# A change to a kernel

A Trainium2 kernel in raw Bass. Each change is traced through the code before it is run; then its result is given, and at the end why.

## The inputs

From the reference program:

~~~python
kernel_name = 'mk_gnn_resnorm_d4_gnn_r8_4f521a'
~~~

The reference program's inputs, by name, type and shape:

~~~text
x: float32 [12500, 64]
src: int32 [200000]
dst: int32 [200000]
edge_attr_16: float32 [200000, 16]
edge_attr_64: float32 [200000, 64]
L0_gnn_W_edge: float32 [16, 1]
L0_gnn_b_edge: float32 [1]
L0_gnn_W_node: float32 [64, 64]
L0_gnn_b_node: float32 [64]
L1_gnn_W_filter: float32 [64, 192]
L1_gnn_b_filter: float32 [64]
L1_gnn_gamma_filter: float32 [64]
L1_gnn_beta_filter: float32 [64]
L1_gnn_W_core: float32 [64, 192]
L1_gnn_b_core: float32 [64]
L1_gnn_gamma_core: float32 [64]
L1_gnn_beta_core: float32 [64]
L2_gnn_W: float32 [64, 64]
L2_gnn_a: float32 [128]
L3_gnn_W1: float32 [64, 64]
L3_gnn_b1: float32 [64]
L3_gnn_W2: float32 [64, 64]
L3_gnn_b2: float32 [64]
~~~

## The kernel

This version passes the check below. Parts that the changes do not touch are left out, as marked.

~~~python
from collections import namedtuple
from contextlib import ExitStack
import concourse.bass as bass
from concourse import mybir
ALU = mybir.AluOpType
ACT = mybir.ActivationFunctionType
AX = mybir.AxisListType
F32 = mybir.dt.float32
BF16 = mybir.dt.bfloat16
I32 = mybir.dt.int32
P = 128
N = 12500
E = 200000
D = 64
K16 = 16
W = -(-N // P)
NP = W * P
FULL_W = N // P
TAIL_N = N - FULL_W * P
T = -(-E // P)
FULL_T = E // P
HALF = E - FULL_T * P
TB = -(-T // P)
TAIL_T = FULL_T - (TB - 1) * P
G = 8
PAIR = 2 * G
S = -(-(T + W - 1) // P) * P
SB = S // P
ITER = S // PAIR
SPAD = S + 2 * PAIR
CHUNKS_S = 4
CH = S // CHUNKS_S
NOWHERE = 1 << 20
TRASH = NP
SROWS = NP + P
# ... lines 36 to 41 stand in the diff
D1 = D + 1
D2 = D + 2
D3 = 3 * D
# ... lines 45 to 51 stand in the diff
    with ExitStack() as ctx:
        def sb(name, shape, dt=F32):
            return ctx.enter_context(nc.sbuf_tensor(name, shape, dt))
        def sem(name):
            return ctx.enter_context(nc.semaphore(name))
        def dram(name, shape, dt=F32):
            return nc.dram_tensor(name, shape, dt, kind="Internal").ap()
        lane_tab = [dram(f"lane_tab{k}", (SROWS, D1)) for k in range(LANES)]
        src_tab = dram("src_tab", (NP, 2 * D))
# ... lines 61 to 67 stand in the diff
        tab = sb("tab", [P, W, 2 * D])
        aux = sb("aux", [P, W, D1])
        src_s = sb("src_s", [P, SPAD])
        dst_s = sb("dst_s", [P, SPAD])
        gate_s = sb("gate_s", [P, SPAD])
        valid_s = sb("valid_s", [P, SPAD])
        place_s = sb("place_s", [3 * 32 + 1, SPAD], I32)
        win_s, row_s, rel_s, rel2_s = (place_s[k * 32:k * 32 + 1, :] for k in range(4))
        buf_a = sb("buf_a", [P, 2, G, 2 * D])
        buf_b = sb("buf_b", [P, 2, G, 2 * D])
        buf_c = sb("buf_c", [P, 2, G, 2 * D])
# ... lines 79 to 85 stand in the diff
        idx = sb("idx", [P, RING, G], I32)
        idxf = sb("idxf", [P, 2, G])
# ... lines 88 to 95 stand in the diff
        zero_b = sb("zero_b", [P, P], BF16)
        below = sb("below", [P, P])
        ids = sb("ids", [P, TB])
        zeros = sb("zeros", [P, ZEROS])
        trash = sb("trash", [P, 1])
        ones = sb("ones", [P, P])
        key = sb("key", [P, TB])
        last_i = sb("last_i", [P, TB], I32)
        t_col = sb("t_col", [P, TB])
# ... lines 105 to 109 left out
        bias3 = sb("bias3", [P, 2, D])
# ... lines 111 to 121 stand in the diff
        g_hot = buf_a[:, 0, :, :].rearrange("p u f -> p (u f)").bitcast(BF16).rearrange("p (b u f) -> p b u f", b=2, u=G)
        g_sum = [buf_d[:, k, :, 0:D] for k in range(2)]
        att_ring = aux_flat[:, 2 * G * P:2 * G * P + RING * G * D2].rearrange("p (q u f) -> p q u f", q=RING, u=G)
        att_rows = [att_ring[:, q, :, :] for q in range(RING)]
        sq = aux_flat[:, G * P:3 * G * P].rearrange("p (b u f) -> p b u f", b=2, u=G)
        ea_s = aux_flat[:, 3 * G * P:5 * G * P].rearrange("p (q u f) -> p q u f", q=4, u=G)
        acc_flat = acc_w[:, :, :].rearrange("p a b -> p (a b)")
# ... lines 129 to 135 left out
        tab_flat = tab[:, :, :].rearrange("p a b -> p (a b)")
        hot2 = tab[:, 8 * G:10 * G, :].rearrange("p (b u) f -> p b u f", b=2)
# ... lines 138 to 147 stand in the diff
        ps = ctx.enter_context(nc.psum_tensor("ps", [P, 8, 512], F32))
        lb_both = ps[:, 4:6, :].rearrange("p c (v f) -> p (c v) f", f=P)
        def region(k, n):
            return ps[:, k // 4, (k % 4) * P:(k % 4) * P + n]
        ps_flat = ps[:, :, :].rearrange("p a b -> p (a b)")
        def regions(bank, n):
            return ps[:, bank:bank + 2, :].rearrange("p c (k f) -> p (c k) f", f=P)[:, :, 0:n]
# ... lines 155 to 158 left out
        src_f = buf_c[:, :, :, :].rearrange("p a b c -> p (a b) c")[:, 0:TB, :]
        dst_f = buf_d[:, :, :, :].rearrange("p a b c -> p (a b) c")[:, 0:TB, :]
        gate_t = aux[:, :, :].rearrange("p a b -> p (a b)")[:, 0:TB * P].rearrange("p (b e) -> p b e", e=P)
        t_row = aux[:, :, :].rearrange("p a b -> p (a b)")[:, TB * P:TB * P + S]
# ... lines 163 to 165 left out
        step_f = acc_flat[:, S:2 * S]
# ... lines 167 to 174 left out
        stage = buf_a[:, :, :, :].rearrange("p a b c -> p (a b) c")
        NAMES = [
# ... lines 177 to 276 left out
            "l1b_messages",
# ... lines 278 to 310 stand in the diff
            "split_rest",
# ... lines 312 to 332 left out
        y_in = [s.l1b_y_in0, s.l1b_y_in1, s.l1b_y_in2, s.l1b_y_in3]
# ... lines 334 to 341 stand in the diff
            return ap.to_broadcast(shape)
        def step_slice(t, g):
            return t[:, bass.ds(g * G, G)]
        def step_col(t, g, u):
            return t[:, bass.ds(g * G + u, 1)]
# ... lines 347 to 352 stand in the diff
            _, v = nc.values_load_multi_w_load_instructions(
                table[:, bass.ds(g * G, 1)], engines=(engine,), min_val=0, max_val=top,
                skip_runtime_bounds_check_because="the table's entries are clamped to it")
            return v[0]
        def one_hot(engine, to, g):
            return engine.tensor_tensor(to, bc(iota[:, :].unsqueeze(1), [P, G, P]),
                                        bc(step_slice(dst_s, g).unsqueeze(2), [P, G, P]), ALU.is_equal)
        def window(t, w, n, start=0):
            return t[:, bass.ds(w, 1), start:start + n].rearrange("p a b -> p (a b)")
# ... lines 362 to 370 left out
        def _(sp):
# ... lines 372 to 412 left out
                    load_ea(6 + 3 * half + b, 3 * half + b, (s.ea_loaded1, s.ea_loaded2)[half])
# ... lines 414 to 419 stand in the diff
            for k, to in ((0, acc[:, :, :]), (1, aux[:, :, :]), (2, tab_l)):
                sp.dma_start(to, lane_rows(k)).then_inc(lane_in[k], 16)
# ... lines 422 to 471 left out
            with sp.Fori(0, ITER // 2 - 1) as i:
                for q in range(4):
                    g = i * 4 + q
# ... lines 475 to 496 stand in the diff
                    sp.dma_start(gcn_tab[k].rearrange("(p w) f -> p w f", p=P)[:, start:end, :],
                                 tab_b[:, start:end, :, :].rearrange("p w r f -> p w (r f)")).then_inc(s.gcn_stored, 16)
            for k, (start, end) in enumerate(OUT_PARTS):
                full = min(end, FULL_W)
                sp.wait_ge(s.result_ready, k + 1)
                sp.dma_start(out[start * P:full * P, :].rearrange("(w p) f -> p w f", p=P), x_n[:, start:full, :]).then_inc(s.result_stored, 16)
# ... lines 503 to 505 left out
        def _(pool):
# ... lines 507 to 509 left out
            pool.iota(step_i, [[1, S]], base=0, channel_multiplier=0).then_inc(s.iotas_made, 1)
            pool.iota(scr_i[:, 0:TB], [[P, TB]], base=0, channel_multiplier=1).then_inc(s.iotas_made, 1)
            pool.memset(x_n[:, FULL_W, :], 0.0).then_inc(s.x_clean, 1)
            pool.wait_ge(s.zeros_made, 1)
            runs = SROWS * D1 // P // ZEROS
# ... lines 515 to 520 stand in the diff
                    pool.wait_ge(s.l0_sums_copied, g + 3)
                    pool.sem_inc(s.passed, 1)
                    for u in range(G):
                        k = u % LANES
                        pool.wait_ge(fill[k], i * 64 + (16 + 32 * b + 16 * (u // LANES)))
                        pool.sem_inc(s.l0_landed if u == LANES - 1 else s.passed, 1)
                        pool.indirect_dma_start(lane_tab[k][:, :], bass.IndirectOffsetOnAxis(ap=idx[:, b, u:u + 1], axis=0),
                                                rows[:, b, u, 0:D1], None, compute_op=ALU.add).then_inc(fill[k], 16)
# ... lines 529 to 548 stand in the diff
            gathers(gcn_tab[1], g_rows, s.g1_indices, s.g1_rows_used)
        @block.scalar
        def _(act):
# ... lines 552 to 562 left out
            def node_copies(base, view):
                def x_copy(c, k):
                    act.activation(xs[k], view[:, bass.ds(c * WPC, WPC), :], ACT.Copy).then_inc(s.node_xs, 1)
                def xt_copy(c, k):
                    act.wait_ge(s.node_xt, c + (base + 1))
                    act.wait_ge(s.node_products, c + (base + 1))
                    act.activation(xt[k], ps[0:D, 2 * k:2 * k + 2, :].rearrange("p a b -> p (a b)")[:, 0:WPC * P],
                                   ACT.Copy).then_inc(s.node_xt_copied, 1)
                for k in range(2):
                    x_copy(k, k)
                with act.Fori(0, CHUNKS // 2 - 1) as i:
                    for k in range(2):
                        xt_copy(i * 2 + k, k)
# ... lines 576 to 581 stand in the diff
                act.wait_ge(s.l0_gates, g + 1)
                act.activation(buf_d[:, b, :, :], regions(2 * b, P), ACT.Copy).then_inc(s.l0_gates_copied, 1)
# ... lines 584 to 595 left out
# ... lines 596 to 610 stand in the diff
            indices(s.l1_indices)
            def l1_copies(g, b):
                act.wait_ge(s.l1_transposed, g + 1)
                act.activation(buf_d[:, b, :, :].rearrange("p u f -> p (u f)"), ps[:, b, :].bitcast(BF16), ACT.Copy)
                act.activation(buf_a[:, b, 0:4, :].rearrange("p u f -> p (u f)"), ps[:, 2 + b, :], ACT.Copy).then_inc(s.l1_trans_copied, 1)
# ... lines 616 to 651 left out
# ... lines 652 to 684 stand in the diff
            std(4)
            def split_parts(conv):
                for part in range(3):
                    for h, (start, end) in enumerate(OUT_PARTS):
                        act.wait_ge(s.split_rest, conv * 6 + 2 * part + h + 1)
# ... lines 690 to 696 stand in the diff
                    next_indices(i, q, s.g0_indices, 2)
# ... lines 698 to 700 left out
            act.wait_ge(s.g0_indices, RING * (TURNS + 1))
# ... lines 702 to 709 left out
        def _(pe):
# ... lines 711 to 734 left out
            for c in range(CHUNKS_S):
                blocks = blocks_of(c)
                pe.wait_ge(s.selected, c + 1)
                for k, t in enumerate((src_f, dst_f, gate_t)):
# ... lines 739 to 744 stand in the diff
                    pe.wait_ge(s.node_xs, c + (base + 1))
                    for w in range(WPC):
# ... lines 747 to 838 left out
            def add_group(left, right, g, bank, n):
                for c in range(2):
                    pe.matmul(ps[:, bank + c, :].rearrange("p (k f) -> p k f", f=P)[:, :, 0:n], zero_b[:, :],
                              bc(ident_b[:, 0:n].unsqueeze(1), [P, 4, n]), start=True, stop=False, skip_group_check=True)
                rel = load8(mybir.EngineType.PE, rel_s, g, (G - 1) * P)
                for u in range(G):
                    last = pe.matmul(ps_flat[:, bass.ds(rel[u] + bank * 512, n)], left[:, u, :], right[:, u, 0:n],
                                     start=False, stop=True, skip_group_check=True)
                return last
# ... lines 848 to 894 left out
            for k in range(4):
# ... lines 896 to 948 stand in the diff
# ... lines 949 to 952 left out
        def _(dve):
            count = [0]
            def link(ins):
                count[0] += 1
                ins.then_inc(s.dve_done, 1)
                dve.wait_ge(s.dve_done, count[0])
# ... lines 959 to 1019 left out
            link(dve.tensor_scalar(row_s[:, 0:S], t_row[32:33, :], float(P), float(E - P), ALU.mult, ALU.min))
            link(dve.tensor_scalar(junk, w_row, float(W - 1), float(P), ALU.min, ALU.mult))
# ... lines 1022 to 1030 stand in the diff
                at = slice(c * CH, (c + 1) * CH)
# ... lines 1032 to 1055 left out
            def to_tab0(c, k):
                for k0, k1 in ((0, 4), (4, 7)):
                    last = dve.tensor_tensor(tab[:, bass.ds(c * WPC + k0, k1 - k0), 0:D], products(4, k0, k1, k)[:, :, 0:D],
# ... lines 1059 to 1080 left out
                    def chain(ins):
                        nonlocal k
                        k += 1
                        ins.then_inc(s.l0_chain, 1)
                        dve.wait_ge(s.l0_chain, i * (2 * KL0) + (b * KL0 + k))
# ... lines 1086 to 1192 left out
            def add_windows(g, bank, w0, n, order):
                a = acc_w[:, bass.ds(w0, G), 0:n]
                dve.wait_ge(order, g + 1)
                return dve.tensor_tensor(a, a, regions(bank, n), ALU.add).then_inc(order, 1)
# ... lines 1197 to 1227 left out
            for k in range(3):
# ... lines 1229 to 1235 stand in the diff
            def to_att_tab(c, k):
                dve.wait_ge(s.stage_free, c + (CHUNKS + 1))
                for k0, k1 in ((0, 4), (4, 7)):
                    pr = products(4, k0, k1, k)
                    to = stage[:, WPC * k + k0:WPC * k + k1, :]
# ... lines 1241 to 1243 left out
                last_stage.then_inc(s.stage_full, 1)
# ... lines 1245 to 1345 stand in the diff
            dinv = mx[:, :]
            dve.tensor_scalar(col_a[:, :], deg[:, :], 1.0, None, ALU.max).then_inc(s.norm_var, 1)
# ... lines 1348 to 1361 left out
            def to_acc(c, k, conv):
                for k0, k1 in ((0, 4), (4, 7)):
                    last = dve.tensor_tensor(acc[:, bass.ds(c * WPC + k0, k1 - k0), 0:D], products(4, k0, k1, k)[:, :, 0:D],
# ... lines 1365 to 1423 left out
~~~

## The check

Each version is built for the chip and then run in the instruction-level simulator with its race detector on. The run must end, and the outputs must be finite and agree with the reference within bounds. A version can fail by a data race, a semaphore race, a deadlock, NaN or inf, wrong values, a read of memory that it has not written, or a refusal by the build. The simulator fills memory that was never written with NaN and refuses most reads of bytes that still belong to an earlier tile. The race detector takes semaphore waits and drains, with what follows from them, as order. Queue order serves between TensorE's matmuls and transposes, except in the row-tile case below; on another engine it does not order a compute instruction's write after an earlier compute instruction's read, whatever the distance. It also counts as data races, when nothing orders them, two engines on one PSUM bank and 32-partition quadrant, reads included; two matmuls from different row tiles of one tiling mode into one bank and quadrant; and two Pool instructions in which different Q7 cores both read or both write the same 16 partitions, the cores being counted from each operand's start partition. A wait on an engine's compute instruction covers its earlier compute instructions. Most reads of SBUF or PSUM bytes last written under another tensor's name are refused, padding included.

## Change 1, to the kernel above

~~~diff
--- before.py
+++ after.py
@@ -36,6 +36,11 @@
 LANES = 4
 RING = 4
 TURNS = S // G // RING
+TT = -(-T // (G * RING))
+T8 = TT * RING * G
+HT = T8 + G
+TREG = 1700
+TPOS = P * 195 * 10
 WPC = 7
 CHUNKS = W // WPC
 OUT_PARTS = ((0, W // 2), (W // 2, W))
@@ -45,7 +50,7 @@
 ZEROS = 195
 BIG = 2.0 ** 100
 EPS = 1e-5
-assert TURNS * RING * G == S and SPAD == S + RING * G and SB == TB and CHUNKS * WPC == W and CHUNKS % 2 == 0 and ITER % 2 == 0 and ITER * PAIR == S and CH <= 512 and SROWS * D1 // P % ZEROS == 0
+assert TPOS >= (S + W) * P and 7 * TREG <= 2 * W * D and TREG >= SPAD and TURNS * RING * G == S and SPAD == S + RING * G and SB == TB and CHUNKS * WPC == W and CHUNKS % 2 == 0 and ITER % 2 == 0 and ITER * PAIR == S and CH <= 512 and SROWS * D1 // P % ZEROS == 0
 def build(nc, x, src, dst, ea16, ea64, w_edge, b_edge, w_node, b_node,
           w_filter, b_filter, gamma_f, beta_f, w_core, b_core, gamma_c, beta_c,
           w_att, a_att, w1, b1, w2, b2, out):
@@ -61,7 +66,9 @@
         att_tab = dram("att_tab", (NP, D2))
         gcn_tab = [dram(f"gcn_tab{k}", (NP, D3), BF16) for k in range(2)]
         y_stash = dram("y_stash", (2 * ITER, P, G * 2 * D))
-        h_stash = dram("h_stash", (2 * ITER, P, G * D2))
+        h_stash = dram("h_stash", (P, HT, D2))
+        t_first_tab = dram("t_first_tab", (TPOS, 1))
+        weight_tab = dram("weight_tab", (P, S))
         x_n = sb("x_n", [P, W, D])
         acc_w = sb("acc_w", [P, W + G, D1])
         acc = acc_w[:, 0:W, :]
@@ -79,7 +86,6 @@
         buf_d = sb("buf_d", [P, 2, G, 2 * D])
         rows = sb("rows", [P, 2, G, D2])
         sums = sb("sums", [P, W, 2])
-        sums_b = sb("sums_b", [P, W, 6], BF16)
         mx = sb("mx", [P, W])
         col_a = sb("col_a", [P, W])
         col_b = sb("col_b", [P, W])
@@ -88,8 +94,6 @@
         srcg = sb("srcg", [P, 2, G])
         dup = sb("dup", [P, 2, G])
         tmp_c = sb("tmp_c", [P, 4, G])
-        ex = sb("ex", [P, 2, G])
-        target = sb("target", [P, 2, G, 2])
         iota = sb("iota", [P, P])
         ident = sb("ident", [P, P])
         ident_b = sb("ident_b", [P, P], BF16)
@@ -111,11 +115,11 @@
         we_bc = sb("we_bc", [P, K16])
         be_c = sb("be_c", [P, 1])
         bn_col = sb("bn_col", [P, 8])
-        bn = sb("bn", [P, 2, 2 * D])
+        carry = sb("carry", [P, 8])
+        first_i = sb("first_i", [P, W], I32)
         deg = sb("deg", [P, W])
         aux_flat = aux[:, :, :].rearrange("p a b -> p (a b)")
         ob = aux_flat[:, 0:G * P].bitcast(BF16).rearrange("p (b u f) -> p b u f", b=2, u=G)
-        ot_b = buf_d[:, 0, :, :].rearrange("p u f -> p (u f)").bitcast(BF16).rearrange("p (b u f) -> p b u f", b=2, u=G)
         def split_rows(buf, k):
             return buf[:, k, :, :].rearrange("p u f -> p (u f)").bitcast(BF16)[:, 0:G * D3].rearrange("p (u f) -> p u f", f=D3)
         g_rows = [split_rows(buf_b, k) for k in range(2)] + [split_rows(buf_c, k) for k in range(2)]
@@ -138,10 +142,21 @@
         lb_hot = [buf_a[:, 0, :, :], buf_a[:, 1, :, :], hot2[:, 0, :, :], hot2[:, 1, :, :]]
         lb_rows = [buf_c[:, k, :, 0:D1] for k in range(2)]
         lb_gate = [buf_d[:, k, :, 0:D] for k in range(2)]
-        h2 = tab_flat[:, 10 * G * 2 * D:10 * G * 2 * D + 2 * G * D2].rearrange("p (b u f) -> p b u f", b=2, u=G)
-        ob4 = aux_flat[:, 0:2 * G * P].bitcast(BF16).rearrange("p (q u f) -> p q u f", q=4, u=G)
-        l2b_h = [rows, h2]
-        l2b_hot, l2b_rows = [buf_a, hot2], [buf_c, buf_b]
+        tables = [tab_flat[:, k * TREG:(k + 1) * TREG] for k in range(7)]
+        dst_e, dst_prev = tables[0][:, 0:S].bitcast(I32), tables[1][:, 0:S].bitcast(I32)
+        upto, back = tables[0][:, 0:S], tables[1][:, 0:S]
+        keep, score = tables[2][:, 0:S], tables[2][:, 0:S]
+        cut_at, hide = tables[3][:, 0:S + 1], tables[4][:, 0:S]
+        t_edge, t_first = tables[5][:, 0:S], tables[6][:, 0:S]
+        weight_e = tables[6][:, 0:S]
+        weight_t = tables[3][:, 0:S].rearrange("p (b e) -> p b e", e=P)
+        weight_s = tables[2][:, 0:SPAD]
+        s_tab = acc_flat[:, 0:S]
+        src_tiles = acc_flat[:, 3 * S:4 * S]
+        only_prev, only_next, keep_row, cut_row, carry_f, carry_b = (acc_flat[:, S + k * P:S + (k + 1) * P] for k in range(6))
+        c_flat = buf_c[:, :, :, :].rearrange("p a b c -> p (a b c)")
+        l2b_rows = [rows[:, k, :, :].rearrange("p u f -> p (u f)") for k in range(2)] + [c_flat[:, k * G * D2:(k + 1) * G * D2] for k in range(2)]
+        l2b_hot = [buf_a[:, 0, :, :], buf_a[:, 1, :, :], buf_b[:, 0, :, :], buf_b[:, 1, :, :]]
         xt_at, xs_at = W * D1 - 2 * WPC * P, W * D1 - 2 * WPC * P - 2 * WPC * D
         xs = [aux_flat[:, xs_at + k * WPC * D:xs_at + (k + 1) * WPC * D].rearrange("p (w f) -> p w f", f=D) for k in range(2)]
         xt = [aux_flat[0:D, xt_at + k * WPC * P:xt_at + (k + 1) * WPC * P] for k in range(2)]
@@ -278,33 +293,35 @@
             "l1b_sums",
             "l1b_added",
             "l2_indices",
-            "l2_not_hot",
-            "l2_scores",
-            "l2_max",
-            "l2_bank_free",
-            "l2_max_kept",
+            "tpos_clean",
+            "src_kept",
+            "src_turned",
+            "src_moved",
+            "deg_ready",
+            "deg_summed",
+            "t_places",
+            "t_stored",
+            "t_loaded",
+            "keys_clean",
+            "keys_loaded",
+            "carry_cols",
+            "carry_rows",
+            "s_turned",
+            "l2_args",
+            "l2_weights",
+            "weights_stored",
+            "weights_in",
+            "weights_turned",
             "h_stored0",
             "h_stored1",
             "h_stored2",
             "h_stored3",
-            "l2_rows_used",
-            "max_done",
             "l2b_h_in0",
             "l2b_h_in1",
             "l2b_h_in2",
             "l2b_h_in3",
-            "l2b_rows_used",
             "l2b_hot",
-            "l2b_transposed",
-            "l2b_trans_copied",
-            "l2b_hot_copied",
-            "l2b_targets",
-            "l2b_chain",
-            "l2b_args",
-            "l2b_weights",
-            "l2b_weighted",
             "l2b_sums",
-            "l2b_bank_free",
             "l2b_added",
             "elu_in",
             "elu_out",
@@ -334,8 +351,9 @@
         h_in = [s.l2b_h_in0, s.l2b_h_in1, s.l2b_h_in2, s.l2b_h_in3]
         e_in = [s.edges_in0, s.edges_in1, s.edges_in2, s.edges_in3]
         rows_in = [s.rows_in0, s.rows_in1, s.rows_in2, s.rows_in3]
-        def rows_landed(engine, i, q, conv):
-            engine.wait_ge(rows_in[q], i * (G * 16) + (conv * TURNS + 1) * (G * 16))
+        TURNS_BEFORE = (0, TURNS, TURNS + TT, 2 * TURNS + TT)
+        def rows_landed(engine, i, q, stage):
+            engine.wait_ge(rows_in[q], i * (G * 16) + (TURNS_BEFORE[stage] + 1) * (G * 16))
         h_stored = [s.h_stored0, s.h_stored1, s.h_stored2, s.h_stored3]
         lane_in = [s.lane_in0, s.lane_in1, s.lane_in2, s.lane_in3]
         def bc(ap, shape):
@@ -347,6 +365,11 @@
         def load8(engine, table, g, top):
             _, v = nc.values_load_multi_w_load_instructions(
                 table[:, bass.ds(g * G, G)], engines=(engine,), min_val=0, max_val=top,
+                skip_runtime_bounds_check_because="the table's entries are clamped to it")
+            return v
+        def load7(engine, table, g, top):
+            _, v = nc.values_load_multi_w_load_instructions(
+                table[:, bass.ds(g * G + 1, G - 1)], engines=(engine,), min_val=0, max_val=top,
                 skip_runtime_bounds_check_because="the table's entries are clamped to it")
             return v
         def load1(engine, table, g, top):
@@ -414,6 +437,7 @@
             sp.wait_ge(s.ea_clean, 3)
             load_ea(12, 0, s.ea_loaded3)
             sp.wait_ge(s.lanes_done, 1)
+            sp.wait_ge(s.src_moved, 1)
             def lane_rows(k):
                 return lane_tab[k][0:NP, :].rearrange("(p w) f -> p w f", p=P)
             tab_l = tab_flat[:, 0:W * D1].rearrange("p (w f) -> p w f", f=D1)
@@ -475,22 +499,39 @@
                     sp.wait_ge(s.l1b_turned, g + 1)
                     load_y(g + 4, q)
             store_tab(att_tab, D2, CHUNKS)
-            with sp.Fori(0, TURNS) as i:
+            for q in range(RING):
+                sp.sem_inc(h_stored[q], 16)
+            full, rest = FULL_T * P // S, FULL_T * P % S
+            at = rest + P - HALF
+            sp.wait_ge(s.keys_clean, 1)
+            sp.dma_start(dst_e[0:full, :], dst[0:full * S].rearrange("(p e) -> p e", e=S)).then_inc(s.keys_loaded, 16)
+            sp.dma_start(dst_e[full:full + 1, 0:rest], dst[full * S:FULL_T * P].rearrange("(a e) -> a e", a=1)).then_inc(s.keys_loaded, 16)
+            sp.dma_start(dst_e[full:full + 1, at:at + HALF], dst[FULL_T * P:E].rearrange("(a e) -> a e", a=1)).then_inc(s.keys_loaded, 16)
+            sp.dma_start(dst_prev[0:1, 1:S], dst[0:S - 1].rearrange("(a e) -> a e", a=1)).then_inc(s.keys_loaded, 16)
+            sp.dma_start(dst_prev[1:full, :], dst[S - 1:full * S - 1].rearrange("(p e) -> p e", e=S)).then_inc(s.keys_loaded, 16)
+            sp.dma_start(dst_prev[full:full + 1, 0:rest], dst[full * S - 1:FULL_T * P - 1].rearrange("(a e) -> a e", a=1)).then_inc(s.keys_loaded, 16)
+            sp.dma_start(dst_prev[full:full + 1, at:at + HALF], dst[FULL_T * P - 1:E - 1].rearrange("(a e) -> a e", a=1)).then_inc(s.keys_loaded, 16)
+            sp.wait_ge(s.t_stored, W * 16)
+            sp.dma_start(t_first, t_first_tab[0:P * S, :].rearrange("(p e) a -> p (e a)", e=S)).then_inc(s.t_loaded, 16)
+            with sp.Fori(0, TT) as i:
+                for q in range(RING):
+                    rows_landed(sp, i, q, 1)
+                    sp.dma_start(h_stash[:, bass.ds(i * (RING * G) + q * G, G), :].rearrange("p u f -> p (u f)"),
+                                 att_rows[q].rearrange("p u f -> p (u f)")).then_inc(h_stored[q], 16)
+            for q in range(RING):
+                sp.wait_ge(h_stored[q], (TT + 1) * 16)
+            def load_h(g, q):
+                t0 = load1(mybir.EngineType.SP, rel2_s, g, T)
+                sp.dma_start(l2b_rows[q], h_stash[:, bass.ds(t0, G), :].rearrange("p u f -> p (u f)")).then_inc(h_in[q], 16)
+            for q in range(RING):
+                load_h(q, q)
+            sp.wait_ge(s.l2_weights, 1)
+            sp.dma_start(weight_tab[:, :], weight_e).then_inc(s.weights_stored, 16)
+            with sp.Fori(0, TURNS - 1) as i:
                 for q in range(RING):
                     g = i * RING + q
-                    rows_landed(sp, i, q, 1)
-                    sp.dma_start(h_stash[bass.ds(g, 1), :, :].rearrange("a p f -> (a p) f"),
-                                 att_rows[q].rearrange("p u f -> p (u f)")).then_inc(h_stored[q], 16)
-                    sp.wait_ge(h_stored[q], i * 16 + 16)
-                    sp.sem_inc(s.passed, 1)
-                    sp.wait_ge(s.l2_scores, g + 1)
-                    sp.sem_inc(s.l2_rows_used, 1)
-            with sp.Fori(0, ITER // 2) as i:
-                for q in range(4):
-                    g = i * 4 + q
-                    sp.wait_ge(s.l2b_rows_used, g + 1)
-                    sp.dma_start(l2b_h[q // 2][:, q % 2, :, :].rearrange("p u f -> p (u f)"),
-                                 h_stash[bass.ds(g, 1), :, :].rearrange("a p f -> (a p) f")).then_inc(h_in[q], 16)
+                    sp.wait_ge(s.l2b_sums, g + (RING + 1))
+                    load_h(g + RING, q)
             for k in range(2):
                 for h, (start, end) in enumerate(OUT_PARTS):
                     sp.wait_ge(s.split_kept, k * 2 + h + 1)
@@ -515,6 +556,8 @@
             for k in range(LANES):
                 pool.dma_start(lane_tab[k].rearrange("(p r) f -> p (r f)", p=P).rearrange("p (a z) -> p a z", z=ZEROS),
                                bc(zeros[:, :].unsqueeze(1), [P, runs, ZEROS])).then_inc(fill[k], 16)
+            pool.dma_start(t_first_tab.rearrange("(p r) f -> p (r f)", p=P).rearrange("p (a z) -> p a z", z=ZEROS),
+                           bc(zeros[:, :].unsqueeze(1), [P, TPOS // P // ZEROS, ZEROS])).then_inc(s.tpos_clean, 16)
             with pool.Fori(0, ITER) as i:
                 for b in range(2):
                     g = i * 2 + b
@@ -529,20 +572,34 @@
             for k in range(LANES):
                 pool.wait_ge(fill[k], 16 + 64 * ITER)
             pool.sem_inc(s.lanes_done, 1)
-            def gathers(table, to, idx_ready, free):
-                with pool.Fori(0, TURNS) as i:
+            def gathers(table, to, idx_ready, free, turns=TURNS, stored=None):
+                with pool.Fori(0, turns) as i:
                     for q in range(RING):
                         pool.wait_ge(idx_ready, i * RING + (q + 1))
                         pool.sem_inc(s.passed, 1)
-                        pool.wait_ge(free, i * RING + (q + 1))
+                        if stored is None:
+                            pool.wait_ge(free, i * RING + (q + 1))
+                        else:
+                            pool.wait_ge(stored[q], i * 16 + 16)
                         pool.sem_inc(s.passed, 1)
                         for u in range(G):
                             pool.indirect_dma_start(to[q][:, u, :], None, table[:, :],
                                                     bass.IndirectOffsetOnAxis(ap=idx[:, q, u:u + 1], axis=0)).then_inc(rows_in[q], 16)
             pool.wait_ge(s.tab_stored, CHUNKS * 16)
             gathers(src_tab, l1_rows, s.l1_indices, s.l1_rows_used)
+            pool.wait_ge(s.tpos_clean, 16)
+            pool.wait_ge(s.t_places, 1)
+            for c in range(CHUNKS):
+                pool.wait_ge(s.node_evacuated, 2 * CHUNKS + c + 3)
+                for w in range(c * WPC, (c + 1) * WPC):
+                    pool.indirect_dma_start(t_first_tab[:, :], bass.IndirectOffsetOnAxis(ap=first_i[:, w:w + 1], axis=0),
+                                            sums[:, w, 0:1], None).then_inc(s.t_stored, 16)
             pool.wait_ge(s.tab_stored, 2 * CHUNKS * 16)
-            gathers(att_tab, att_rows, s.l2_indices, s.l2_rows_used)
+            gathers(att_tab, att_rows, s.l2_indices, None, TT, h_stored)
+            pool.wait_ge(s.weights_stored, 16)
+            for b in range(TB):
+                pool.indirect_dma_start(weight_t[:, b, :], None, weight_tab.rearrange("p (b e) -> (p b) e", e=P),
+                                        bass.IndirectOffsetOnAxis(ap=last_i[:, b:b + 1], axis=0)).then_inc(s.weights_in, 16)
             pool.wait_ge(s.gcn_stored, 32)
             gathers(gcn_tab[0], g_rows, s.g0_indices, s.g0_rows_used)
             pool.wait_ge(s.gcn_stored, 64)
@@ -576,6 +633,8 @@
                         x_copy(i * 2 + (k + 2), k)
                 for k in range(2):
                     xt_copy(CHUNKS - 2 + k, k)
+            act.wait_ge(s.src_turned, 1)
+            act.activation(src_tiles, ps_flat[:, 0:S], ACT.Copy).then_inc(s.src_kept, 1)
             act.wait_ge(s.node_in, 1)
             node_copies(0, x_n)
             def l0_gates_copy(g, b):
@@ -596,15 +655,19 @@
             l0_gates_copy(2 * ITER - 1, 1)
             l0_rows_copy(2 * ITER - 2, 0)
             l0_rows_copy(2 * ITER - 1, 1)
+            act.activation(gate_s[:, 0:S], src_tiles, ACT.Copy).then_inc(s.src_moved, 1)
             def std(n):
                 act.wait_ge(s.norm_var, n)
                 act.activation(col_b[:, :], col_a[:, :], ACT.Sqrt).then_inc(s.norm_std, 1)
-            def indices(ready):
+            def indices(ready, table=src_s):
                 for q in range(RING):
-                    act.activation(idx[:, q, :], src_s[:, q * G:q * G + G], ACT.Copy).then_inc(ready, 1)
-            def next_indices(i, q, ready, conv):
-                rows_landed(act, i, q, conv)
-                act.activation(idx[:, q, :], src_s[:, bass.ds(i * (RING * G) + (RING * G + q * G), G)], ACT.Copy).then_inc(ready, 1)
+                    act.activation(idx[:, q, :], table[:, q * G:q * G + G], ACT.Copy).then_inc(ready, 1)
+            def next_indices(i, q, ready, stage, table=src_s):
+                rows_landed(act, i, q, stage)
+                if stage == 1:
+                    act.activation(s_tab[:, bass.ds(i * (RING * G) + q * G, G)],
+                                   att_rows[q][:, :, D1:D2].rearrange("p u a -> p (u a)"), ACT.Copy)
+                act.activation(idx[:, q, :], table[:, bass.ds(i * (RING * G) + (RING * G + q * G), G)], ACT.Copy).then_inc(ready, 1)
             std(1)
             act.wait_ge(s.node_in, 3)
             node_copies(CHUNKS, x_n)
@@ -652,33 +715,13 @@
             act.wait_ge(s.node_in, 5)
             node_copies(2 * CHUNKS, x_n)
             act.wait_ge(s.l1_indices, RING * (TURNS + 1))
-            indices(s.l2_indices)
-            with act.Fori(0, TURNS) as i:
+            indices(s.l2_indices, gate_s)
+            with act.Fori(0, TT) as i:
                 for q in range(RING):
-                    next_indices(i, q, s.l2_indices, 1)
-            def l2b_copies(i, half):
-                for b in range(2):
-                    act.wait_ge(s.l2b_transposed, i * 2 + (b + 1))
-                    act.activation(ot_b[:, b, :, :].rearrange("p u f -> p (u f)"), ps[:, b, :].bitcast(BF16), ACT.Copy).then_inc(s.l2b_trans_copied, 1)
-            def l2b_hots(i, half, later):
-                for b in range(2):
-                    if later:
-                        act.wait_ge(s.l2b_sums, i * 2 + (b - 1))
-                    act.activation(l2b_hot[half][:, b, :, :], ob4[:, 2 * half + b, :, :], ACT.Copy).then_inc(s.l2b_hot_copied, 1)
-            def l2b_turn(i, half, later):
-                act.wait_ge(s.l2b_args, i + 1)
-                act.activation(ex[:, :, :], tmp_c[:, 2:4, :], ACT.Exp).then_inc(s.l2b_weights, 1)
-                l2b_copies(i + 1, 1 - half)
-                l2b_hots(i + 1, 1 - half, later)
+                    next_indices(i, q, s.l2_indices, 1, gate_s)
             act.preload_act_table_set("natural_log_exp_and_others")
-            l2b_copies(0, 0)
-            l2b_hots(0, 0, False)
-            l2b_turn(0, 0, False)
-            with act.Fori(0, ITER // 2 - 1) as i:
-                for half in (1, 0):
-                    l2b_turn(i * 2 + (2 - half), half, True)
-            act.wait_ge(s.l2b_args, ITER)
-            act.activation(ex[:, :, :], tmp_c[:, 2:4, :], ACT.Exp).then_inc(s.l2b_weights, 1)
+            act.wait_ge(s.l2_args, 1)
+            act.activation(weight_e, score, ACT.Exp).then_inc(s.l2_weights, 1)
             act.wait_ge(s.elu_in, 1)
             act.activation(scratch, scratch, ACT.Exp).then_inc(s.elu_out, 1)
             std(3)
@@ -690,7 +733,7 @@
                         act.activation(tab_b[:, start:end, part, :], rest_d[:, start:end, :],
                                        ACT.Copy).then_inc(s.split_part if part < 2 else s.split_kept, 1)
             split_parts(0)
-            act.wait_ge(s.l2_indices, RING * (TURNS + 1))
+            act.wait_ge(s.l2_indices, RING * (TT + 1))
             indices(s.g0_indices)
             with act.Fori(0, TURNS) as i:
                 for q in range(RING):
@@ -739,6 +782,10 @@
                     for n, b in enumerate(blocks):
                         last = pe.matmul(ps[:, k, 0:CH], t[:, b, :], sel[:, n, :], start=(n == 0), stop=(n == len(blocks) - 1))
                 last.then_inc(s.select_done, 1)
+            pe.wait_ge(s.steps_made, CHUNKS_S)
+            for b in range(TB):
+                last = pe.transpose(region(b, P), src_f[:, b, :], ident[:, :])
+            last.then_inc(s.src_turned, 1)
             pe.sem_inc(s.node_products, 2)
             def node_product(base, rhs, n, per_bank):
                 def transposes(c, k):
@@ -896,53 +943,46 @@
                 lb_products(2 * ITER - 4 + k, k, ITER // 2 - 1, 2 * ITER - 4 + k)
             for k in range(2):
                 lb_products(2 * ITER + k, k, 0, 2 * ITER + k)
+            pe.wait_ge(s.deg_ready, 1)
+            pe.matmul(ps[:, 0, 0:W], below[:, :], deg[:, :], start=True, stop=True)
+            pe.matmul(ps[:, 1, 0:W], ones[:, :], deg[:, :], start=True, stop=True).then_inc(s.deg_summed, 1)
             pe.wait_ge(s.node_in, 5)
             node_product(2 * CHUNKS, wt[0:D, TA:TA + D2], D2, 4)
+            def to_rows(n, cols):
+                pe.wait_ge(s.carry_cols, n)
+                for k, col in cols:
+                    last = pe.matmul(region(k, P), bc(col, [P, P]), ident[:, :], start=True, stop=True)
+                last.then_inc(s.carry_rows, 1)
+            to_rows(1, [(16, carry[:, 0:1])])
+            to_rows(2, [(20, t_edge[:, S - 1:S])])
+            pe.wait_ge(s.l2_indices, RING * (TT + 1))
+            pe.wait_ge(s.keys_clean, 2)
+            by_block = s_tab.rearrange("p (q b) -> p b q", b=TB)
+            for b in range(TB):
+                last = pe.transpose(region(b, P), by_block[:, b, :], ident[:, :])
+            last.then_inc(s.s_turned, 1)
+            to_rows(3, [(24, upto[:, S - 1:S]), (28, carry[:, 1:2])])
+            pe.wait_ge(s.weights_in, TB * 16)
+            for b in range(TB):
+                last = pe.transpose(region(b, P), weight_t[:, b, :], ident[:, :])
+            last.then_inc(s.weights_turned, 1)
             with pe.Fori(0, TURNS) as i:
                 for q in range(RING):
-                    b = q % 2
                     g = i * RING + q
-                    rows_landed(pe, i, q, 1)
-                    pe.wait_ge(s.l2_not_hot, g + 1)
-                    pe.wait_ge(s.l2_bank_free, g + 1)
+                    bank = 4 + 2 * (q % 2)
+                    pe.wait_ge(s.l2b_added, g + 1)
+                    for c in range(2):
+                        pe.matmul(ps[:, bank + c, :].rearrange("p (k f) -> p k f", f=P)[:, :, 0:D1], zero_b[:, :],
+                                  bc(ident_b[:, 0:D1].unsqueeze(1), [P, 4, D1]), start=True, stop=False, skip_group_check=True)
+                    rel = load8(mybir.EngineType.PE, rel_s, g, (G - 1) * P)
+                    at = load7(mybir.EngineType.PE, rel2_s, g, (G - 1) * D2)
+                    pe.wait_ge(s.l2b_hot, g + 1)
+                    pe.wait_ge(h_in[q], i * 16 + 16)
                     for u in range(G):
-                        pe.matmul(region(8 * b + u, P), buf_a[:, b, u, :], ident[:, :], start=True, stop=False)
-                        last = pe.matmul(region(8 * b + u, P), bc(att_rows[q][:, u, D1:D2], [P, P]), ident[:, :], start=False, stop=True)
-                    last.then_inc(s.l2_scores, 1)
-            pe.wait_ge(s.max_done, 1)
-            def l2b_transposes(g, q):
-                pe.wait_ge(s.l2b_hot, g + 1)
-                for u in range(G):
-                    last = pe.transpose(ps[:, q % 2, :].bitcast(BF16)[:, u * P:u * P + P], ob4[:, q, u, :], ident_b[:, :])
-                last.then_inc(s.l2b_transposed, 1)
-            def l2b_targets(g, b):
-                ws = load8(mybir.EngineType.PE, win_s, g, W - 1)
-                pe.wait_ge(s.l2b_trans_copied, g + 1)
-                for u in range(G):
-                    last = pe.matmul(ps[:, 2, 6 * (b * G + u):6 * (b * G + u) + 6], ot_b[:, b, u, :], window(sums_b, ws[u], 6), start=True, stop=True)
-                last.then_inc(s.l2b_targets, 1)
-            def l2b_sums(g, half, b):
-                pe.wait_ge(s.l2b_hot_copied, g + 1)
-                pe.wait_ge(s.l2b_weighted, g + 1)
-                pe.wait_ge(s.l2b_bank_free, g + 1)
-                add_group(l2b_hot[half][:, b, :, :], l2b_rows[half][:, b, :, :], g, 4 + 2 * b, D1).then_inc(s.l2b_sums, 1)
-            def l2b_turn(i, half):
-                for b in range(2):
-                    l2b_transposes(i * 2 + (b + 2), 2 * (1 - half) + b)
-                l2b_sums(i * 2, half, 0)
-                for b in range(2):
-                    l2b_targets(i * 2 + (b + 2), b)
-                l2b_sums(i * 2 + 1, half, 1)
-            for b in range(2):
-                l2b_transposes(b, b)
-            for b in range(2):
-                l2b_targets(b, b)
-            with pe.Fori(0, ITER // 2 - 1) as i:
-                for half in range(2):
-                    l2b_turn(i * 2 + half, half)
-            l2b_turn(ITER - 2, 0)
-            for b in range(2):
-                l2b_sums(2 * ITER - 2 + b, 1, b)
+                        right = l2b_rows[q][:, 0:D1] if u == 0 else l2b_rows[q][:, bass.ds(at[u - 1], D1)]
+                        last = pe.matmul(ps_flat[:, bass.ds(rel[u] + bank * 512, D1)], l2b_hot[q][:, u, :], right,
+                                         start=False, stop=True, skip_group_check=True)
+                    last.then_inc(s.l2b_sums, 1)
             aggregate(s.g0_hot, 2, s.g0_bank_free, s.g0_sums)
             pe.wait_ge(s.node_in, 6)
             node_product(3 * CHUNKS, w12[:, 0, :], D, 4)
@@ -1022,9 +1062,12 @@
             w_grp = junk.rearrange("p (a u) -> p a u", u=G)
             link(dve.tensor_tensor(rel_s[:, 0:S].rearrange("p (a u) -> p a u", u=G), w_grp[64:65],
                                    bc(w_grp[64:65, :, 0:1], [1, S // G, G]), ALU.subtract))
-            rel2 = rel2_s[:, 0:S].rearrange("p (a u) -> p a u", u=G)
-            link(dve.tensor_tensor(step_f[96:97, :].rearrange("p (a u) -> p a u", u=G), w_grp[96:97], bc(w_grp[96:97, :, 0:1], [1, S // G, G]), ALU.subtract))
-            link(dve.tensor_scalar(rel2, step_f[96:97, :].rearrange("p (a u) -> p a u", u=G), 2.0, None, ALU.mult))
+            in_group = rel2_s[:, 0:S].rearrange("p (a u) -> p a u", u=G)
+            t_grp = t_row[96:97, :].rearrange("p (a u) -> p a u", u=G)
+            t_diff = step_f[96:97, :].rearrange("p (a u) -> p a u", u=G)
+            link(dve.tensor_tensor(t_diff, t_grp, bc(t_grp[:, :, 0:1], [1, S // G, G]), ALU.subtract))
+            link(dve.tensor_scalar(in_group, t_diff, float(D2), None, ALU.mult))
+            link(dve.tensor_copy(in_group[:, :, 0:1], t_grp[:, :, 0:1]))
             dve.sem_inc(s.places_made, 1)
             dve.sem_inc(s.select_done, 1)
             for c in range(CHUNKS_S):
@@ -1229,7 +1272,21 @@
                 lb_step(2 * ITER + k, k, 2 * ITER + k)
             dve.wait_ge(s.l1b_added, 2 * ITER + 1)
             link(dve.tensor_copy(deg[:, :], last_d))
+            dve.sem_inc(s.deg_ready, 1)
+            link(dve.tensor_copy(last_i[:, :], t_col[:, :]))
             link(dve.scalar_tensor_tensor(sums_d, x_n[:, :, :], 2.0, sums_d, ALU.mult, ALU.add))
+            dve.wait_ge(s.deg_summed, 1)
+            link(dve.tensor_tensor_scan(col_a[:, :], ones[:, 0:W], ps[:, 1, 0:W], 0.0, ALU.mult, ALU.add))
+            link(dve.tensor_tensor(col_a[:, :], col_a[:, :], ps[:, 0, 0:W], ALU.subtract))
+            link(dve.tensor_tensor(col_a[:, :], col_a[:, :], deg[:, :], ALU.subtract))
+            link(dve.tensor_scalar(col_b[:, :], col_a[:, :], float(FULL_T * P), float(P - HALF), ALU.is_ge, ALU.mult))
+            link(dve.tensor_tensor(col_a[:, :], col_a[:, :], col_b[:, :], ALU.add))
+            link(dve.tensor_scalar(col_b[:, :], iota[:, 0:W], float(P), float(S * P), ALU.mult, ALU.add))
+            link(dve.tensor_scalar(col_b[:, :], col_b[:, :], ids[:, 0:1], None, ALU.add))
+            link(dve.tensor_tensor(col_a[:, :], col_a[:, :], col_b[:, :], ALU.subtract))
+            link(dve.scalar_tensor_tensor(col_a[:, :], deg[:, :], 0.0, col_a[:, :], ALU.is_gt, ALU.mult))
+            link(dve.tensor_tensor(first_i[:, :], col_a[:, :], col_b[:, :], ALU.add))
+            dve.sem_inc(s.t_places, 1)
             norm(sums_d, 2)
             dve.sem_inc(s.node_in, 1)
             link(dve.memset(stage[:, 0:2 * WPC, D:D1], 1.0))
@@ -1245,101 +1302,84 @@
                 last.then_inc(s.node_evacuated, 1)
             chunks(2 * CHUNKS, to_att_tab)
             dve.wait_ge(s.stage_free, 2 * CHUNKS + 2)
-            dve.memset(mx[:, :], -BIG).then_inc(s.l2_max_kept, 1)
-            dve.sem_inc(s.l2_bank_free, 2)
-            dve.sem_inc(s.l2_rows_used, RING)
-            with dve.Fori(0, ITER) as i:
-                for b in range(2):
-                    g = i * 2 + b
-                    for u in range(G):
-                        last = dve.tensor_scalar(buf_a[:, b, u, :], iota[:, :], step_col(dst_s, g, u), -BIG, ALU.not_equal, ALU.mult)
-                    last.then_inc(s.l2_not_hot, 1)
-                for b in range(2):
-                    g = i * 2 + b
-                    ws = load8(mybir.EngineType.DVE, win_s, g, W - 1)
-                    dve.wait_ge(s.l2_scores, g + 1)
-                    dve.tensor_reduce(tmp_c[:, b, :], regions(2 * b, P), AX.X, ALU.max).then_inc(s.l2_max, 1)
-                    dve.wait_ge(s.l2_max, g + 1)
-                    dve.sem_inc(s.l2_bank_free, 1)
-                    for u in range(G):
-                        m = mx[:, bass.ds(ws[u], 1)]
-                        dve.wait_ge(s.l2_max_kept, g * G + (u + 1))
-                        dve.tensor_tensor(m, m, tmp_c[:, b, u:u + 1], ALU.max).then_inc(s.l2_max_kept, 1)
-            dve.wait_ge(s.l2_max_kept, S + 1)
-            sc, mxc = sums[:, :, 0:1].rearrange("p w a -> p (w a)"), sums[:, :, 1:2].rearrange("p w a -> p (w a)")
-            link(dve.tensor_tensor(col_a[:, :], mx[:, :], sc, ALU.add))
-            link(dve.scalar_tensor_tensor(mxc, col_a[:, :], 0.2, col_a[:, :], ALU.mult, ALU.max))
-            rest = col_b[:, :]
-            for k, v in enumerate((sc, mxc)):
-                for part in range(3):
-                    v_b = sums_b[:, :, 2 * part + k:2 * part + k + 1].rearrange("p w a -> p (w a)")
-                    link(dve.tensor_copy(v_b, v if part == 0 else rest))
-                    if part < 2:
-                        link(dve.tensor_tensor(rest, v if part == 0 else rest, v_b, ALU.subtract))
-            dve.sem_inc(s.max_done, 1)
-            dve.memset(acc_w[:, :, :], 0.0).then_inc(s.l2b_added, 1)
-            dve.sem_inc(s.l2b_rows_used, 4)
-            dve.sem_inc(s.l2b_sums, 2)
-            dve.sem_inc(s.l2b_bank_free, 2)
-            KL2 = 4
-            def l2b_scores(i, half, turn):
-                k = 0
-                def chain(ins):
-                    nonlocal k
-                    k += 1
-                    ins.then_inc(s.l2b_chain, 1)
-                    dve.wait_ge(s.l2b_chain, i * KL2 + k)
-                per_edge = ps[:, 2, 0:6 * PAIR].rearrange("p (v q k) -> p v k q", k=2, q=3)
-                score = tmp_c[:, 0:2, :].rearrange("p b u -> p (b u)")
-                st = target[:, :, :, :].rearrange("p b u k -> p (b u) k")
-                dve.wait_ge(s.l2b_targets, i * 2 + 2)
-                chain(dve.tensor_reduce(st, per_edge, AX.X, ALU.add))
-                for b in range(2):
-                    dve.wait_ge(h_in[2 * half + b], turn * 16 + 16)
-                chain(dve.tensor_tensor(score, l2b_h[half][:, :, :, D1:D2].rearrange("p b u a -> p (b u a)"),
-                                        st[:, :, 0:1].rearrange("p v a -> p (v a)"), ALU.add))
-                chain(dve.scalar_tensor_tensor(score, score, 0.2, score, ALU.mult, ALU.max))
-                chain(dve.tensor_tensor(score, score, st[:, :, 1:2].rearrange("p v a -> p (v a)"), ALU.subtract))
-                dve.tensor_scalar(tmp_c[:, 2:4, :].rearrange("p b u -> p (b u)"), score, 0.0, None, ALU.min).then_inc(s.l2b_args, 1)
-                assert k == KL2
-            def l2b_add(g, b):
-                w0 = load1(mybir.EngineType.DVE, win_s, g, W - 1)
-                dve.wait_ge(s.l2b_sums, g + 3)
-                add_windows(g, 4 + 2 * b, w0, D1, s.l2b_added)
-                dve.wait_ge(s.l2b_added, g + 2)
-                dve.sem_inc(s.l2b_bank_free, 1)
-            def l2b_pair(i, half, turn, first, last):
-                l2b_scores(i, half, turn)
-                if not last:
-                    if not first:
-                        dve.wait_ge(s.l2b_hot_copied, i * 2)
-                    for b in range(2):
-                        one_hot(dve, ob4[:, 2 * (1 - half) + b, :, :], i * 2 + (b + 2)).then_inc(s.l2b_hot, 1)
-                if not first:
-                    l2b_add(i * 2 - 2, 0)
-                dve.wait_ge(s.l2b_weights, i + 1)
-                for b in range(2):
-                    dve.tensor_tensor(l2b_rows[half][:, b, :, 0:D1], l2b_h[half][:, b, :, 0:D1],
-                                      bc(ex[:, b, :].unsqueeze(2), [P, G, D1]), ALU.mult).then_inc(s.l2b_weighted, 1)
-                if not first:
-                    l2b_add(i * 2 - 1, 1)
-                for b in range(2):
-                    dve.wait_ge(s.l2b_weighted, i * 2 + b + 1)
-                    dve.sem_inc(s.l2b_rows_used, 1)
-            for b in range(2):
-                one_hot(dve, ob4[:, b, :, :], b).then_inc(s.l2b_hot, 1)
-            l2b_pair(0, 0, 0, True, False)
-            with dve.Fori(0, ITER // 2 - 1) as i:
-                for half in (1, 0):
-                    l2b_pair(i * 2 + (2 - half), half, i + (1 - half), False, False)
-            l2b_pair(ITER - 1, 1, ITER // 2 - 1, False, True)
-            for b in range(2):
-                l2b_add(2 * ITER - 2 + b, b)
+            link(dve.memset(dst_e, -1))
+            link(dve.memset(dst_prev, -1))
+            dve.sem_inc(s.keys_clean, 1)
+            link(dve.memset(s_tab[:, T8:S], 0.0))
+            dve.sem_inc(s.keys_clean, 1)
+            for mask, step in ((only_prev, -1.0), (only_next, 1.0)):
+                link(dve.tensor_scalar(carry[:, 2:3], ids[:, 0:1], step, None, ALU.add))
+                link(dve.tensor_scalar(mask, iota[:, :], carry[:, 2:3], -BIG, ALU.not_equal, ALU.mult))
+            dve.wait_ge(s.keys_loaded, 16 * 7)
+            link(dve.tensor_tensor(keep, dst_e, dst_prev, ALU.is_equal))
+            link(dve.tensor_reduce(carry[:, 0:1], keep, AX.X, ALU.min))
+            dve.sem_inc(s.carry_cols, 1)
+            link(dve.tensor_scalar(cut_at[:, 0:S], keep, 1.0, BIG, ALU.subtract, ALU.mult))
+            link(dve.memset(cut_at[:, S:S + 1], 0.0))
+            link(dve.tensor_scalar(hide, dst_e, 0.0, -BIG, ALU.is_lt, ALU.mult))
+            dve.wait_ge(s.carry_rows, 1)
+            link(dve.tensor_copy(keep_row, region(16, P)))
+            link(dve.tensor_scalar(cut_row, keep_row, 1.0, BIG, ALU.subtract, ALU.mult))
+            def into(k, row, mask):
+                link(dve.tensor_tensor(row, row, mask, ALU.add))
+                link(dve.tensor_reduce(carry[:, k:k + 1], row, AX.X, ALU.max))
+            dve.wait_ge(s.t_loaded, 16)
+            link(dve.tensor_tensor_scan(t_edge, keep, t_first, 0.0, ALU.mult, ALU.add))
+            dve.sem_inc(s.carry_cols, 1)
+            dve.wait_ge(s.carry_rows, 2)
+            link(dve.tensor_tensor_scan(carry_f, keep_row, region(20, P), 0.0, ALU.mult, ALU.add))
+            into(3, carry_f, only_prev)
+            link(dve.tensor_tensor_scan(t_edge, keep, t_first, carry[:, 3:4], ALU.mult, ALU.add))
+            dve.wait_ge(s.s_turned, 1)
+            link(dve.tensor_tensor(score, ps_flat[:, 0:S], hide, ALU.add))
+            link(dve.tensor_tensor_scan(upto, cut_at[:, 0:S], score, -BIG, ALU.add, ALU.max))
+            link(dve.tensor_tensor_scan(back[:, ::-1], cut_at[:, 1:S + 1][:, ::-1], score[:, ::-1], -BIG, ALU.add, ALU.max))
+            link(dve.tensor_tensor(carry[:, 1:2], back[:, 0:1], cut_at[:, 0:1], ALU.add))
+            dve.sem_inc(s.carry_cols, 1)
+            dve.wait_ge(s.carry_rows, 3)
+            link(dve.tensor_tensor_scan(carry_f, cut_row, region(24, P), -BIG, ALU.add, ALU.max))
+            link(dve.tensor_tensor_scan(carry_b[:, ::-1], cut_row[:, ::-1], region(28, P)[:, ::-1], -BIG, ALU.add, ALU.max))
+            into(4, carry_f, only_prev)
+            into(5, carry_b, only_next)
+            link(dve.tensor_tensor_scan(upto, cut_at[:, 0:S], score, carry[:, 4:5], ALU.add, ALU.max))
+            link(dve.tensor_tensor_scan(back[:, ::-1], cut_at[:, 1:S + 1][:, ::-1], score[:, ::-1], carry[:, 5:6], ALU.add, ALU.max))
+            link(dve.tensor_tensor(upto, upto, back, ALU.max))
+            link(dve.tensor_tensor(upto, upto, t_edge, ALU.add))
+            link(dve.scalar_tensor_tensor(upto, upto, 0.2, upto, ALU.mult, ALU.max))
+            link(dve.tensor_tensor(score, score, t_edge, ALU.add))
+            link(dve.scalar_tensor_tensor(score, score, 0.2, score, ALU.mult, ALU.max))
+            link(dve.tensor_tensor(score, score, upto, ALU.subtract))
+            dve.sem_inc(s.l2_args, 1)
+            link(dve.memset(acc_w[:, :, :], 0.0))
+            dve.sem_inc(s.l2b_added, 2)
+            dve.sem_inc(s.l2b_sums, RING)
+            dve.wait_ge(s.l2_weights, 1)
+            link(dve.memset(weight_s[:, S:SPAD], 0.0))
+            dve.wait_ge(s.weights_turned, 1)
+            link(dve.tensor_copy(weight_s[:, 0:S], ps_flat[:, 0:S]))
+            def weighted_hot(g, q):
+                dve.wait_ge(s.l2b_sums, g + 1)
+                for u in range(G):
+                    last = dve.tensor_scalar(l2b_hot[q][:, u, :], iota[:, :], step_col(dst_s, g, u), step_col(weight_s, g, u),
+                                             ALU.is_equal, ALU.mult)
+                last.then_inc(s.l2b_hot, 1)
+            weighted_hot(0, 0)
+            with dve.Fori(0, TURNS) as i:
+                for q in range(RING):
+                    g = i * RING + q
+                    weighted_hot(g + 1, (q + 1) % RING)
+                    w0 = load1(mybir.EngineType.DVE, win_s, g, W - 1)
+                    dve.wait_ge(s.l2b_sums, g + (RING + 1))
+                    a = acc_w[:, bass.ds(w0, G), 0:D1]
+                    dve.wait_ge(s.l2b_added, g + 2)
+                    dve.tensor_tensor(a, a, regions(4 + 2 * (q % 2), D1), ALU.add).then_inc(s.l2b_added, 1)
+            dve.wait_ge(s.l2b_added, 2 * ITER + 2)
             link(dve.tensor_scalar(col_a[:, :], last_d, 1e-30, None, ALU.max))
             link(dve.reciprocal(col_b[:, :], col_a[:, :]))
             link(dve.tensor_tensor(sums_d, sums_d, bc(col_b[:, :].unsqueeze(2), [P, W, D]), ALU.mult))
             dve.tensor_scalar(scratch, sums_d, 0.0, None, ALU.min).then_inc(s.elu_in, 1)
             link(dve.scalar_tensor_tensor(sums_d, sums_d, 0.0, x_n[:, :, :], ALU.max, ALU.add))
+            link(dve.tensor_scalar(rel2_s[:, 0:S], rel_s[:, 0:S], 2.0, None, ALU.mult))
             dve.wait_ge(s.elu_out, 1)
             link(dve.scalar_tensor_tensor(sums_d, scratch, -1.0, sums_d, ALU.add, ALU.add))
             norm(sums_d, 3)
~~~

### Trace

1. The diff, in order.
 - Constants: TT = ceil(1563/32) = 49, T8 = 1568, HT = 1576, TREG = 1700, TPOS = 249600. With S = 1664, SPAD = 1696, W = 98, TURNS = 52.
 - Tensors: `h_stash` is now (P, HT, D2); `t_first_tab`, `weight_tab`, `carry`, `first_i` are new; `sums_b`, `ex`, `target`, `bn` go.
 - Views: seven `tables` in `tab`; `s_tab`, `src_tiles`, mask rows in `acc_flat`; ring buffers in `rows`, `buf_c`, `buf_a`, `buf_b`.
 - Semaphores of the attention stage replaced; `rows_landed` takes a stage.
 - SP: key loads, `t_first` load, stash of 49 turns, `load_h`, weight store.
 - Pool: zeroing of `t_first_tab`, scatters of `sums`, 49 gather turns, weight gathers.
 - ACT: `src_tiles`, `gate_s` refill, `s_tab`, one Exp.
 - PE: source transposes (banks 0-3), degree sums (banks 0, 1), `to_rows` (banks 4-7), score and weight transposes, new sum loop.
 - DVE: `rel2_s` contents, first positions, scans, weighted one-hots, window adds, `rel2_s` rewritten as 2*rel.

2. Space and bounds. 7*1700 = 11900 <= 12544; `cut_at` needs 1665 of 1700. `src_tiles` ends at 4*1664 = 6656 of 106*65 = 6890. Scatter places end at (1664+98)*128 = 225536 < 249600. SBUF shrinks: 1176+64+128+1024 bytes leave, 32+392 come. Closed.

3. Does `load_h` read never-written columns 1568..1575 of `h_stash`? A step is tile plus window. The last window has 84 nodes, and if the degree averages 16 the last tiles lie wholly in window 97, so step 1656 has t = 1559. The DMA reads 1559..1566, all below 1568. Successive tiles start at least one step apart, so differences in a group are at most 7 and `at` + D1 is at most 462+65 = 527 of 528. This closes for an ordinary draw of `dst`.

4. Early source transposes. PE waits `steps_made` for 4, then writes banks 0-3; ACT copies under `src_turned`. Nothing printed waits on `src_kept`. Can PE overwrite the banks early? ACT's next printed instructions include `x_copy` with `node_xs`, and PE waits `node_xs` before its transposes; that wait covers the earlier ACT copy. `src_tiles` is moved to `gate_s` before `src_moved`, which SP awaits before loading `acc`. Whether a left-out writer of `buf_c` is ordered after the new PE read, and whether `gate_s` has a later reader, stands in lines left out.

5. Order of gathers. Block b transposed gives [lane, tile b*128+p], which is what the 49 turns index; the last index read is column 1599 < 1696. Trip i, slot q waits `h_stored[q]` >= 16i+16: SP supplies 16 first, then 16 per store. ACT's read of the score column precedes its index increment, which Pool awaits next trip. Last ACT count is 4+196 = 200 = RING*(TT+1). `TURNS_BEFORE` gives 0, 52, 101, 153. Closed.

6. Positions of nodes. `col_a` is inclusive column total minus the `below` sum minus own degree; this is the exclusive prefix if `below` selects higher partitions, whose construction is left out. Adding 64 at 199936 matches `at` = 256+64 = 320 in row 120. Zero-degree nodes go to S*P + w*P + p, distinct. All values are below 2^24. Pool awaits `tpos_clean`, `t_places` and `node_evacuated` by chunk; SP awaits all 98*16. The rule on unique indices in one scatter holds.

7. Scans. In the gap both keys are -1, so `keep` is 1 and the state passes through; the tail's previous key is loaded from the true edge. Row 0's carry of -BIG in `carry[:, 3:4]` meets keep 0 at position 0, giving a finite zero. The backward scan at j uses `cut_at[j+1]`; the row carry adds `cut_at[:, 0:1]`. Masks leave exactly partition p-1 or p+1. `upto` dominates `score` through the same monotone operations, so Exp has arguments <= 0; gap lanes get about -2.5e29, hence weight 0. Finite.

8. Layout of scores. `by_block` takes tile q*13+b; its transpose puts lane e at b*128+e in row q, flat position (q*13+b)*128+e. `weight_tab` is viewed as "(p b) e", the same tile number, and gathered by `t_col`. It returns by transposes as [lane, step]. The copy of `t_col` into `last_i` is linked well before the Pool waits.

9. Overlays. `keep` becomes `score` only after both `t_edge` scans. `dst_e` becomes `upto` after `hide`. ACT writes `weight_e` over `t_first` after `l2_args`; Pool fills `tables[3]` only after ACT and SP. `weight_s` covers `score` after `l2_weights`, and its tail is memset. `s_tab[T8:S]` is memset and PE awaits `keys_clean` 2. The `acc_w` memset follows `s_turned`. Each is ordered by a chain of waits.

10. Operand rules. Each DVE instruction has at most one PSUM tensor input. `to_rows` broadcasts a column as stationary operand, giving out[m,n] = col[n]. Regions 16, 20, 24, 28 are different banks. Reversed views are plain negative steps; the Trainium skill states no bar against them in a scan.

11. Sum loop. `l2b_added` starts at 2: PE g=0 needs 1, g=1 needs 2, g=2 needs 3, made by the add of g=0 on the same banks. `l2b_sums` starts at 4: DVE adds g after g+5, one-hot 4 waits for 5, SP reloads g+4 after g+5. Middle g=100: PE awaits 101 adds, DVE 105 sums. Last g=207: one-hot 208 waits 209, which g=204 supplies; DVE awaits 212 and finally 210 adds. DVE's preset of `l2b_sums` precedes the first `l2b_hot`, so PE's increments follow it. Each `h_in[q]` has one DMA in flight. Zero matmuls cover two banks with `start=True`, then additions.

12. Waits across engines. SP needs `keys_clean` from DVE, then scatters; DVE needs `t_loaded`; PE serves `to_rows` 1, 2, then scores, then 3, in DVE's order. SP preloads four slots before `l2_weights`, with nothing in the way. No cycle.

13. `rel2_s` is rewritten as 2*rel before the next convolution. SP's and PE's earlier reads are covered by `h_in` and `l2b_sums`. Does `aggregate` load it before waiting on DVE? Its body is left out. The partition-96 and partition-64 starts belong to one input and one output, so no two-input quadrant rule applies.

14. Weighing. No fault is certain in the printed lines. The riskiest accesses are the early transposes of `src_f` in `buf_c` and the `rel2_s` rewrite against PE's later loads, both partly behind left-out lines. The sharpest count, the last `load_h`, closes with `t0` = 1559. A pass is the likelier forecast, with a data race next.

Verdict before the run: it passes the check (chance of passing: 70 in 100).

### Result

The version passed the check. It also gave the right result on a Trainium2 chip.

## Why change 1 passed

A near version failed with a semaphore race:

~~~text
SemaphoreRace: PE (I-5674) waits for semaphore $233 l2b_added >= 1, which can be met by DVE (I-8351) (incremented it to 1) and also by DVE (I-8352) (incremented it to 2): on hardware the wait may pass after either.
~~~

From that version to this one:

~~~diff
--- before.py
+++ after.py
@@ -1351,6 +1351,6 @@
             link(dve.tensor_tensor(score, score, upto, ALU.subtract))
             dve.sem_inc(s.l2_args, 1)
-            dve.memset(acc_w[:, :, :], 0.0).then_inc(s.l2b_added, 1)
-            dve.sem_inc(s.l2b_added, 1)
+            link(dve.memset(acc_w[:, :, :], 0.0))
+            dve.sem_inc(s.l2b_added, 2)
             dve.sem_inc(s.l2b_sums, RING)
             dve.wait_ge(s.l2_weights, 1)
~~~

The preset of `l2b_added` that frees both accumulator bank pairs to PE must not be made of two increments with nothing to order them; here it is one increment. PE waits `pe.wait_ge(s.l2b_added, g + 1)`, so groups 0 and 1 need 1 and 2. DVE runs `link(dve.memset(acc_w[:, :, :], 0.0))`, which waits on `dve_done`, and then `dve.sem_inc(s.l2b_added, 2)`. The count goes from 0 to 2 in one step, and only after the memset has completed. Group 2 needs 3, which the window add of group 0 supplies; that add also reads the banks PE reuses.

The near version put the first increment on the memset and made the second with `dve.sem_inc(s.l2b_added, 1)`, with no wait between. The skill's PSUM page separates engine instructions, whose updates fire on completion, from sequencer instructions, which may fire while engine work is in flight. Either could therefore come first. The message says the PE wait for >= 1 can be met by I-8351 or by I-8352, which take the count to 1 and to 2: these are the memset and the `sem_inc`, the only lines that differ. The deciding rule, that a wait must not be meetable by either of two increments when the one it does not count is ordered neither after the wait nor after the one it counts, fits the message. The passing version has no such pair. The later adds are ordered by `dve.wait_ge(s.l2b_added, g + 2)`.

The trace in hindsight. The forecast was right. Step 11 decided it: "`l2b_added` starts at 2", with PE needing 1, 2 and then 3, and a final count of 2 + 208 = 210. It recounts correctly, but it never asked how the 2 is reached, which is where the near version failed; step 9 only ordered the memset after `s_turned`. Steps 4, 6 and 13 rested partly on left-out lines: other users of `buf_c` and `gate_s`, the content of `below`, and the body of `aggregate`. The pass shows no race there for the input that was run. Step 3 rests on an ordinary draw of `dst`; other draws were not run.

To carry over. When a change presets a semaphore for another engine's first waits, check whether the preset is one increment issued after a wait on the initialising write, or an engine increment and a sequencer increment with nothing to order them.
